# A change to a kernel

A Trainium2 kernel in Tile for eight cores. Each change is traced through the code before it is run; then its result is given, and at the end why.

## The inputs

From the reference program:

~~~python
kernel_name = 'mk_flamingo_gated_d2_seqx_r8_a7bb2d'
~~~

The reference program's inputs, by name, type and shape, before any split over the cores:

~~~text
x: bfloat16 [64, 64, 256]
ctx_2048: bfloat16 [64, 64, 256]
g_xattn: bfloat16 [2]
g_ffn: bfloat16 [2]
L0_xattn_q_w: bfloat16 [256, 2048]
L0_xattn_q_b: bfloat16 [2048]
L0_xattn_k_w: bfloat16 [256, 2048]
L0_xattn_k_b: bfloat16 [2048]
L0_xattn_v_w: bfloat16 [256, 2048]
L0_xattn_v_b: bfloat16 [2048]
L0_xattn_ki_w: bfloat16 [256, 2048]
L0_xattn_ki_b: bfloat16 [2048]
L0_xattn_vi_w: bfloat16 [256, 2048]
L0_xattn_vi_b: bfloat16 [2048]
L0_xattn_o_w: bfloat16 [2048, 256]
L0_xattn_o_b: bfloat16 [256]
L0_xattn_nq_s: bfloat16 [2048]
L0_xattn_nkt_s: bfloat16 [2048]
L0_xattn_nki_s: bfloat16 [2048]
L0_ffn_W: bfloat16 [256, 256]
L0_ffn_b: bfloat16 [256]
L0_ffn_lora_A: bfloat16 [8, 16, 256]
L0_ffn_lora_B: bfloat16 [8, 256, 16]
L0_ffn_gate_w: bfloat16 [8, 256]
L0_ffn_gate_b: bfloat16 [8]
L1_ffn_A: bfloat16 [8, 64, 256]
L1_ffn_Bw: bfloat16 [8, 256, 64]
L1_ffn_Wg: bfloat16 [8, 256]
~~~

## The kernel

This version passes the check below.

~~~python
from concourse import bass, mybir
from concourse.masks import make_identity
from concourse.kernels.custom_comms.mesh import tile_mesh_allreduce_device
ACT = mybir.ActivationFunctionType
ALU = mybir.AluOpType
AX = mybir.AxisListType
F32 = mybir.dt.float32
BF = mybir.dt.bfloat16
HF = mybir.dt.float16
CORES = ("core_a", "core_b", "hbm")
GROUPS = [list(range(8))]
def input_shard_spec():
    return {"x": (CORES, None, None), "ctx_2048": (CORES, None, None)}
def kernel(tc, ins, outs):
    nc = tc.nc
    out = outs[0]
    pid = nc.sync.partition_id()
    pidg = nc.gpsimd.partition_id()
    from contextlib import ExitStack
    with ExitStack() as es:
        cst = es.enter_context(tc.tile_pool(name="cst", bufs=1))
        wk2 = es.enter_context(tc.tile_pool(name="wk2", bufs=2))
        wk3 = es.enter_context(tc.tile_pool(name="wk3", bufs=3))
        ps = es.enter_context(tc.tile_pool(name="ps", bufs=8, space=bass.MemoryType.PSUM))
        turn = [0]
        def bank(dt=F32, tag=None, bufs=2):
            if tag is None:
                tag = "tl%d" % (turn[0] % 2)
                turn[0] += 1
            return ps.tile([128, 512 if dt == F32 else 1024], dt, name="bank", tag=tag, bufs=bufs)
        c_sb = cst.tile([128, 4, 258], BF, name="c_sb")
        x_sb = cst.tile([128, 4, 256], BF, name="x_sb")
        ksl = cst.tile([128, 2, 256], BF, name="ksl")
        qsl = cst.tile([128, 2, 256], BF, name="qsl")
        bsl = cst.tile([128, 2, 2], BF, name="bsl")
        W = lambda n: ins["L0_xattn_" + n].rearrange("(k p) n -> p k n", p=128)
        for dst, n in ((ksl, "ki_w"), (qsl, "q_w")):
            nc.sync.dma_start(out=dst[:], in_=ins["L0_xattn_" + n][:, bass.ds(pid * 256, 256)].rearrange("(k p) n -> p k n", p=128))
        nc.scalar.dma_start(out=x_sb[:], in_=ins["x"].rearrange("(t b) s d -> (b s) t d", b=2))
        nc.scalar.dma_start(out=c_sb[:, :, 0:256], in_=ins["ctx_2048"].rearrange("(t b) s d -> (b s) t d", b=2))
        for w, n in enumerate(("ki_b", "q_b")):
            nc.gpsimd.dma_start(out=bsl[:, w, :], in_=ins["L0_xattn_" + n][bass.ds(pidg * 256, 256)].rearrange("(k p) -> p k", p=128), allow_slow_non_contiguous=True)
        brow = cst.tile([80, 128], BF, name="brow")
        for i, n in enumerate(("q_b", "nq_s", "nki_s", "ki_b", "vi_b")):
            nc.gpsimd.dma_start(out=brow[16 * i : 16 * i + 16, :], in_=ins["L0_xattn_" + n].rearrange("(h d) -> h d", d=128))
        grow = cst.tile([1, 4], BF, name="grow")
        nc.gpsimd.dma_start(out=grow[:, 0:2], in_=ins["g_xattn"].rearrange("(a b) -> a b", a=1))
        nc.gpsimd.dma_start(out=grow[:, 2:4], in_=ins["g_ffn"].rearrange("(a b) -> a b", a=1))
        rows = cst.tile([1, 520], BF, name="rows")
        nc.gpsimd.dma_start(out=rows[:, 0:256], in_=ins["L0_ffn_b"].rearrange("(a b) -> a b", a=1))
        nc.gpsimd.dma_start(out=rows[:, 256:264], in_=ins["L0_ffn_gate_b"].rearrange("(a b) -> a b", a=1))
        nc.gpsimd.dma_start(out=rows[:, 264:520], in_=ins["L0_xattn_o_b"].rearrange("(a b) -> a b", a=1))
        wq = cst.tile([128, 2, 2048], BF, name="wq")
        wkk = cst.tile([128, 2, 2048], BF, name="wkk")
        wv = cst.tile([128, 2, 2048], BF, name="wv")
        wo = cst.tile([128, 16, 256], BF, name="wo")
        for dst, n in ((wq, "q_w"), (wv, "vi_w"), (wkk, "ki_w")):
            for c in range(2):
                cs = slice(1024 * c, 1024 * c + 1024)
                nc.sync.dma_start(out=dst[:, :, cs], in_=ins["L0_xattn_" + n][:, cs].rearrange("(k p) n -> p k n", p=128))
        nc.sync.dma_start(out=wo[:], in_=ins["L0_xattn_o_w"].rearrange("(h p) n -> p h n", p=128))
        fw = cst.tile([128, 2, 256], BF, name="fw")
        nc.sync.dma_start(out=fw[:], in_=ins["L0_ffn_W"].rearrange("(k p) n -> p k n", p=128))
        fa = cst.tile([128, 256], BF, name="fa")
        nc.sync.dma_start(out=fa[:], in_=ins["L0_ffn_lora_A"].rearrange("e r d -> (e r) d"))
        fb = cst.tile([128, 2, 8, 16], BF, name="fb")
        for k in range(2):
            nc.sync.dma_start(out=fb[:, k], in_=ins["L0_ffn_lora_B"][:, 128 * k : 128 * k + 128, :].rearrange("e o r -> o e r"))
        gw = cst.tile([16, 256], BF, name="gw")
        nc.gpsimd.dma_start(out=gw[0:8, :], in_=ins["L0_ffn_gate_w"][:, :])
        nc.gpsimd.dma_start(out=gw[8:16, :], in_=ins["L1_ffn_Wg"][:, :])
        ma = cst.tile([128, 4, 256], BF, name="ma")
        nc.sync.dma_start(out=ma[:], in_=ins["L1_ffn_A"].rearrange("e r d -> (e r) d").rearrange("(k p) d -> p k d", p=128))
        mb = cst.tile([128, 2, 8, 64], BF, name="mb")
        for k in range(2):
            nc.sync.dma_start(out=mb[:, k], in_=ins["L1_ffn_Bw"][:, 128 * k : 128 * k + 128, :].rearrange("e o r -> o e r"))
        idf = cst.tile([128, 128], F32, name="idf")
        idb = cst.tile([128, 128], BF, name="idb")
        onef = cst.tile([128, 128], F32, name="onef")
        oneb = cst.tile([1, 128], BF, name="oneb")
        make_identity(nc, idf[:])
        nc.vector.tensor_copy(idb[:], idf[:])
        nc.vector.memset(onef[:], 1.0)
        mhalf = cst.tile([128, 4], F32, name="mhalf")
        nc.vector.memset(mhalf[:], -0.5)
        nc.vector.memset(oneb[:], 1.0)
        nc.vector.memset(c_sb[:, :, 256:257], 2.0)
        idh = cst.tile([128, 128], HF, name="idh")
        nc.vector.tensor_copy(idh[:], idf[:])
        def tr(dst, src, k=128):
            nc.tensor.transpose(dst, src, (idh if src.dtype == HF else idb)[0:k, 0:k])
        gpart = cst.tile([128, 2, 2, 260], BF, name="gpart")
        gshard = cst.tile([16, 2, 2, 260], BF, name="gshard")
        gsum = cst.tile([128, 2, 2, 260], BF, name="gsum")
        nc.vector.memset(gpart[:, :, :, 256:260], 0.0)
        for w, sl in enumerate((ksl, qsl)):
            pt = bank(BF)
            wst = wk2.tile([128, 2, 258], BF, name="wst")
            for i in range(2):
                for k in range(2):
                    tr(pt[:, 256 * i + 128 * k : 256 * i + 128 * k + 128], sl[:, k, 128 * i : 128 * i + 128])
            nc.vector.tensor_copy(wst[:, :, 0:256], pt[:, 0:512].rearrange("p (i d) -> p i d", i=2))
            nc.vector.tensor_copy(wst[:, :, 256:257], bsl[:, w, :].unsqueeze(2))
            for dt in range(2):
                pg = bank()
                for i in range(2):
                    nc.tensor.matmul(pg[:, 0:257], lhsT=wst[:, i, 128 * dt : 128 * dt + 128], rhs=wst[:, i, 0:257], start=i == 0, stop=i == 1)
                nc.scalar.copy(gpart[:, w, dt, 0:257], pg[:, 0:257])
        fl = lambda a: a.rearrange("p a b c -> p (a b c)")
        tile_mesh_allreduce_device(tc, fl(gsum[:]), fl(gpart[:]), fl(gshard[:]), replica_groups=GROUPS)
        tg4 = cst.tile([1, 4], F32, name="tg4")
        nc.scalar.activation(tg4[:], grow[:], ACT.Tanh)
        pc = bank()
        nc.tensor.matmul(pc[:, 0:4], lhsT=onef[0:1, :], rhs=tg4[:], start=True, stop=True)
        tg = cst.tile([128, 4], F32, name="tg")
        nc.vector.tensor_copy(tg[:], pc[:, 0:4])
        htx1 = cst.tile([128, 1], F32, name="htx1")
        nc.vector.tensor_scalar(htx1[:], tg[:, 1:2], 0.5, None, op0=ALU.mult)
        tf1x4 = cst.tile([128, 1], F32, name="tf1x4")
        nc.vector.tensor_scalar(tf1x4[:], tg[:, 3:4], 4.0, None, op0=ALU.mult)
        pb = bank(BF)
        tr(pb[:, 0:80], brow[:], 80)
        bT = cst.tile([128, 5, 16], F32, name="bT")
        nc.vector.tensor_copy(bT[:].rearrange("p a b -> p (a b)"), pb[:, 0:80])
        vibT = cst.tile([128, 16], BF, name="vibT")
        nc.vector.tensor_copy(vibT[:], pb[:, 64:80])
        qsc = cst.tile([128, 16], F32, name="qsc")
        nc.vector.scalar_tensor_tensor(qsc[:], bT[:, 1, :], float(128.0**-0.5), bT[:, 2, :], op0=ALU.mult, op1=ALU.mult)
        qbs = cst.tile([128, 16], F32, name="qbs")
        nc.vector.tensor_mul(qbs[:], bT[:, 0, :], qsc[:])
        b2 = cst.tile([128, 2], F32, name="b2")
        junk16 = wk2.tile([128, 16], F32, name="junk16")
        for w, i in enumerate((3, 0)):
            nc.vector.scalar_tensor_tensor(junk16[:], bT[:, i, :], 1.0, bT[:, i, :], op0=ALU.mult, op1=ALU.mult, accum_out=b2[:, w : w + 1])
        pc2 = bank()
        nc.tensor.matmul(pc2[:, 0:2], lhsT=onef[:], rhs=b2[:], start=True, stop=True)
        bb = cst.tile([128, 2], F32, name="bb")
        nc.vector.tensor_scalar(bb[:], pc2[:, 0:2], 1.0 / 2048, 1e-6, op0=ALU.mult, op1=ALU.add)
        cT = cst.tile([128, 2, 512], BF, name="cT")
        for t in range(4):
            pt = bank(BF)
            for k in range(2):
                tr(pt[:, 128 * k : 128 * k + 128], c_sb[:, t, 128 * k : 128 * k + 128])
            nc.scalar.copy(cT[:, :, 128 * t : 128 * t + 128], pt[:, 0:256].rearrange("p (k n) -> p k n", k=2))
        def stats(src):
            st = wk3.tile([128, 6], F32, name="st")
            mv = wk3.tile([128, 2], F32, name="mv", bufs=6)
            rs = wk3.tile([128, 1], F32, name="rs", bufs=6)
            nc.vector.bn_stats(st[:], src)
            nc.vector.bn_aggr(mv[:], st[:])
            nc.vector.tensor_scalar(mv[:, 1:2], mv[:, 1:2], 1e-5, None, op0=ALU.add)
            nc.gpsimd.tensor_tensor(rs[:], mv[:, 1:2], mhalf[:, 0:1], op=ALU.pow)
            return mv, rs
        def layernorm(dst, src):
            mv, rs = stats(src)
            nc.vector.tensor_scalar(dst, src, mv[:, 0:1], rs[:], op0=ALU.subtract, op1=ALU.mult)
        xn = cst.tile([128, 4, 258], HF, name="xn")
        nc.vector.memset(xn[:, :, 256:257], 2.0)
        xT = cst.tile([128, 2, 512], HF, name="xT")
        for t in range(4):
            layernorm(xn[:, t, 0:256], x_sb[:, t, :])
            pt = bank(HF)
            for k in range(2):
                tr(pt[:, 128 * k : 128 * k + 128], xn[:, t, 128 * k : 128 * k + 128])
            nc.scalar.copy(xT[:, :, 128 * t : 128 * t + 128], pt[:, 0:256].rearrange("p (k n) -> p k n", k=2))
        qT = cst.tile([128, 16, 512], HF, name="qT")
        for h in range(16):
            pq = bank()
            for k in range(2):
                nc.tensor.matmul(pq[:], lhsT=wq[:, k, 128 * h : 128 * h + 128], rhs=xT[:, k, :], start=k == 0, stop=k == 1)
            nc.scalar.activation(qT[:, h, :], pq[:], ACT.Identity, bias=qbs[:, h : h + 1], scale=qsc[:, h : h + 1])
        v = cst.tile([128, 4, 2048], HF, name="v")
        for t in range(4):
            for c in range(4):
                pv = bank()
                for k in range(2):
                    nc.tensor.matmul(pv[:], lhsT=cT[:, k, 128 * t : 128 * t + 128], rhs=wv[:, k, 512 * c : 512 * c + 512], start=k == 0, stop=k == 1)
                (nc.vector.tensor_copy if c % 2 else nc.scalar.copy)(v[:, t, 512 * c : 512 * c + 512], pv[:])
        ssq = cst.tile([128, 2, 4], F32, name="ssq")
        rkq = cst.tile([128, 2, 4], F32, name="rkq")
        for w, (tT, ta) in enumerate(((cT, c_sb), (xT, xn))):
            for t in range(4):
                py = bank()
                for k in range(2):
                    nc.tensor.matmul(py[:, 0:257], lhsT=tT[:, k, 128 * t : 128 * t + 128], rhs=gsum[:, w, k, 0:257], start=k == 0, stop=k == 1)
                junk = wk2.tile([128, 257], BF, name="junk")
                nc.vector.scalar_tensor_tensor(junk[:], py[:, 0:257], 1.0, ta[:, t, 0:257], op0=ALU.mult, op1=ALU.mult, accum_out=ssq[:, w, t : t + 1])
            nc.vector.tensor_scalar(rkq[:, w, :], ssq[:, w, :], 1.0 / 2048, bb[:, w : w + 1], op0=ALU.mult, op1=ALU.add)
            nc.gpsimd.tensor_tensor(rkq[:, w, :], rkq[:, w, :], mhalf[:], op=ALU.pow)
        prk = bank()
        for t in range(4):
            dg = wk2.tile([128, 128], F32, name="dg")
            nc.vector.tensor_scalar(dg[:], idf[:], rkq[:, 0, t : t + 1], None, op0=ALU.mult)
            nc.tensor.matmul(prk[:, 128 * t : 128 * t + 128], lhsT=onef[:], rhs=dg[:], start=True, stop=True)
        rkb = cst.tile([128, 512], F32, name="rkb")
        nc.scalar.copy(rkb[:], prk[:])
        kT = cst.tile([128, 16, 512], HF, name="kT")
        for h in range(16):
            pk = bank()
            for k in range(2):
                nc.tensor.matmul(pk[:], lhsT=wkk[:, k, 128 * h : 128 * h + 128], rhs=cT[:, k, :], start=k == 0, stop=k == 1)
            nc.vector.scalar_tensor_tensor(kT[:, h, :], pk[:], bT[:, 3, h : h + 1], rkb[:], op0=ALU.add, op1=ALU.mult)
        pbias = bank()
        for h in range(16):
            nc.tensor.matmul(pbias[0:1, 0:256], lhsT=vibT[:, h : h + 1], rhs=wo[:, h, :], start=h == 0, stop=False)
        nc.tensor.matmul(pbias[0:1, 0:256], lhsT=oneb[:, 0:1], rhs=rows[:, 264:520], start=False, stop=True)
        obr = cst.tile([1, 256], F32, name="obr")
        nc.scalar.copy(obr[:], pbias[0:1, 0:256])
        pob = bank()
        nc.tensor.matmul(pob[:, 0:256], lhsT=onef[0:1, :], rhs=obr[:], start=True, stop=True)
        obt = cst.tile([128, 256], F32, name="obt")
        nc.vector.tensor_scalar(obt[:], pob[:, 0:256], tg[:, 0:1], None, op0=ALU.mult)
        pfb = bank()
        nc.tensor.matmul(pfb[:, 0:264], lhsT=oneb[:], rhs=rows[:, 0:264], start=True, stop=True)
        tfb = cst.tile([128, 256], F32, name="tfb")
        nc.vector.tensor_scalar(tfb[:], pfb[:, 0:256], tg[:, 2:3], None, op0=ALU.mult)
        gbb = cst.tile([128, 8], F32, name="gbb")
        nc.vector.tensor_copy(gbb[:], pfb[:, 256:264])
        negsel = cst.tile([8, 8, 64], BF, name="negsel")
        nc.vector.tensor_scalar(negsel[:], idf[0:8, 0:8].unsqueeze(2).broadcast_to([8, 8, 64]), -1.0, None, op0=ALU.mult)
        base = cst.tile([128, 4, 256], F32, name="base")
        rsc = cst.tile([128, 4], F32, name="rsc")
        nc.vector.reduce_sum(rsc[:], c_sb[:, :, 0:256], axis=AX.X)
        nc.vector.tensor_scalar(rsc[:], rsc[:], htx1[:], None, op0=ALU.mult)
        for t in range(4):
            nc.vector.scalar_tensor_tensor(base[:, t, :], x_sb[:, t, :], rsc[:, t : t + 1], obt[:], op0=ALU.add, op1=ALU.add)
        ffT = cst.tile([128, 2, 392], BF, name="ffT")
        bfT = cst.tile([128, 256], BF, name="bfT")
        gwT = cst.tile([128, 2, 8], BF, name="gwT")
        a1T = cst.tile([128, 2, 512], BF, name="a1T")
        b1T = cst.tile([128, 4, 256], BF, name="b1T")
        pt = bank(BF)
        for k in range(2):
            for o in range(2):
                tr(pt[:, 256 * k + 128 * o : 256 * k + 128 * o + 128], fw[:, o, 128 * k : 128 * k + 128])
            tr(pt[:, 512 + 128 * k : 640 + 128 * k], fa[:, 128 * k : 128 * k + 128])
            tr(pt[:, 768 + 128 * k : 896 + 128 * k], fb[:, k].rearrange("p e r -> p (e r)"))
        nc.scalar.copy(ffT[:, :, 0:256], pt[:, 0:512].rearrange("p (k n) -> p k n", k=2))
        nc.scalar.copy(ffT[:, :, 264:392], pt[:, 512:768].rearrange("p (k n) -> p k n", k=2))
        nc.scalar.copy(bfT[:], pt[:, 768:1024])
        pt = bank(BF)
        for k in range(2):
            tr(pt[:, 16 * k : 16 * k + 16], gw[:, 128 * k : 128 * k + 128], 16)
        nc.scalar.copy(ffT[:, :, 256:264], pt[:, 0:32].rearrange("p (k n) -> p k n", k=2)[:, :, 0:8])
        nc.scalar.copy(gwT[:], pt[:, 0:32].rearrange("p (k n) -> p k n", k=2)[:, :, 8:16])
        pt = bank(BF)
        for k in range(2):
            for e in range(4):
                tr(pt[:, 512 * k + 128 * e : 512 * k + 128 * e + 128], ma[:, e, 128 * k : 128 * k + 128])
        nc.vector.tensor_copy(a1T[:].rearrange("p k n -> p (k n)"), pt[:])
        pt = bank(BF)
        for e in range(4):
            for k in range(2):
                tr(pt[:, 256 * e + 128 * k : 256 * e + 128 * k + 128], mb[:, k, 2 * e : 2 * e + 2, :].rearrange("p e r -> p (e r)"))
        nc.vector.tensor_copy(b1T[:].rearrange("p k n -> p (k n)"), pt[:])
        x4 = cst.tile([128, 4, 256], BF, name="x4")
        every = cst.tile([128, 4, 8, 256], BF, name="every")
        outv = out.rearrange("(r t b) s d -> t (b s) r d", r=8, t=4)
        def transpose_pair(src, tag):
            hT = wk2.tile([128, 2, 128], HF, name="hT", bufs=3)
            pt = bank(HF, tag)
            for k in range(2):
                tr(pt[:, 128 * k : 128 * k + 128], src[:, 128 * k : 128 * k + 128])
            nc.scalar.copy(hT[:].rearrange("p k n -> p (k n)"), pt[:, 0:256])
            return hT
        pns = {}
        def softmax(t):
            T0 = 128 * t
            pn = wk2.tile([128, 16, 64], HF, name="pn")
            for g in range(2):
                sc = bank(F32, "at", 4)
                for h in range(8):
                    for b in range(2):
                        q = slice(T0 + 64 * b, T0 + 64 * b + 64)
                        nc.tensor.matmul(sc[64 * b : 64 * b + 64, 64 * h : 64 * h + 64], lhsT=qT[:, 8 * g + h, q], rhs=kT[:, 8 * g + h, q], start=h == 0, stop=False, skip_group_check=True)
                s3 = sc[:].rearrange("p (h l) -> p h l", h=8)
                mx = wk3.tile([128, 8], BF, name="mx")
                nc.vector.reduce_max(mx[:], s3, axis=AX.X)
                pmt = bank(BF, "at", 4)
                tr(pmt[0:8, 0:128], mx[:])
                mxT = wk3.tile([8, 128], BF, name="mxT")
                nc.scalar.copy(mxT[:], pmt[0:8, 0:128])
                nc.tensor.matmul(sc[:], lhsT=mxT[:], rhs=negsel[:].rearrange("p h l -> p (h l)"), start=False, stop=True, skip_group_check=True)
                pe = wk3.tile([128, 8, 64], HF, name="pe")
                nc.scalar.activation(pe[:], s3, ACT.Exp, scale=rkq[:, 1, t : t + 1])
                dn = wk3.tile([128, 8], F32, name="dn")
                nc.vector.reduce_sum(dn[:], pe[:], axis=AX.X)
                nc.vector.reciprocal(dn[:], dn[:])
                nc.gpsimd.tensor_tensor(pn[:, 8 * g : 8 * g + 8, :], pe[:], dn[:].unsqueeze(2).broadcast_to([128, 8, 64]), op=ALU.mult)
            pns[t] = pn
        x1s = {}
        def attend(t):
            pn = pns.pop(t)
            pT = wk2.tile([128, 16, 64], HF, name="pT")
            ptb = bank(HF, "at", 4)
            for b in range(2):
                q = slice(64 * b, 64 * b + 64)
                for h in range(16):
                    nc.tensor.transpose(ptb[q, 64 * h : 64 * h + 64], pn[q, h, :], idh[q, q])
            nc.scalar.copy(pT[:].rearrange("p h s -> p (h s)"), ptb[:])
            oT = wk2.tile([128, 16, 2, 64], HF, name="oT")
            for g in range(2):
                for b in range(2):
                    q = slice(64 * b, 64 * b + 64)
                    po = bank(F32, "at", 4)
                    for h in range(8):
                        hh = 128 * (8 * g + h)
                        nc.tensor.matmul(po[:, 64 * h : 64 * h + 64], lhsT=v[q, t, hh : hh + 128], rhs=pT[q, 8 * g + h, :], start=True, stop=True)
                    (nc.scalar.copy if b else nc.vector.tensor_copy)(oT[:, 8 * g : 8 * g + 8, b, :], po[:].rearrange("p (h s) -> p h s", h=8))
            pa = bank(F32, "at", 4)
            for h in range(16):
                nc.tensor.matmul(pa[:, 0:256], lhsT=oT[:, h].rearrange("p b s -> p (b s)"), rhs=wo[:, h, :], start=h == 0, stop=h == 15)
            x1 = wk2.tile([128, 256], F32, name="x1")
            nc.vector.scalar_tensor_tensor(x1[:], pa[:, 0:256], tg[:, 0:1], base[:, t, :], op0=ALU.mult, op1=ALU.add)
            x1s[t] = x1
        def tail(t):
            T0 = 128 * t
            tag = "tl%d" % (t % 2)
            x1 = x1s.pop(t)
            mv, rs = stats(x1[:])
            h0 = wk2.tile([128, 256], HF, name="h0")
            nc.vector.tensor_scalar(h0[:], x1[:], mv[:, 0:1], None, op0=ALU.subtract)
            x1b = wk2.tile([128, 256], F32, name="x1b")
            nc.gpsimd.tensor_add(x1b[:], x1[:], tfb[:])
            rs0 = wk2.tile([128, 1], F32, name="rs0")
            nc.gpsimd.tensor_mul(rs0[:], rs[:], tg[:, 2:3])
            hT = transpose_pair(h0, tag)
            py = bank(F32, tag)
            for k in range(2):
                nc.tensor.matmul(py[:, 0:392], lhsT=hT[:, k, :], rhs=ffT[:, k, :], start=k == 0, stop=False, skip_group_check=True)
            lg = wk2.tile([128, 8], F32, name="lg")
            nc.vector.scalar_tensor_tensor(lg[:], py[:, 256:264], rs[:], gbb[:], op0=ALU.mult, op1=ALU.add)
            m8 = wk2.tile([128, 8], F32, name="m8")
            nc.vector.max(m8[:], lg[:])
            nm = wk2.tile([128, 1], F32, name="nm")
            nc.vector.tensor_scalar(nm[:], m8[:, 0:1], -1.0, None, op0=ALU.mult)
            ge = wk2.tile([128, 8], F32, name="ge")
            nc.scalar.activation(ge[:], lg[:], ACT.Exp, bias=nm[:])
            gs = wk2.tile([128, 1], F32, name="gs")
            gm = wk2.tile([128, 8], F32, name="gm")
            nc.vector.scalar_tensor_tensor(gm[:], lg[:], m8[:, 1:2], ge[:], op0=ALU.is_ge, op1=ALU.mult, accum_out=gs[:])
            nc.vector.reciprocal(gs[:], gs[:])
            xa = wk2.tile([128, 8, 16], HF, name="xa")
            nc.vector.scalar_tensor_tensor(xa[:], py[:, 264:392].rearrange("p (e r) -> p e r", e=8), gs[:], gm[:].unsqueeze(2).broadcast_to([128, 8, 16]), op0=ALU.mult, op1=ALU.mult)
            pg = bank(HF, tag)
            tr(pg[:, 0:128], xa[:].rearrange("p e r -> p (e r)"))
            xaT = wk2.tile([128, 128], HF, name="xaT")
            nc.scalar.copy(xaT[:], pg[:, 0:128])
            nc.tensor.matmul(py[:, 0:256], lhsT=xaT[:], rhs=bfT[:], start=False, stop=True, skip_group_check=True)
            x2 = wk2.tile([128, 256], F32, name="x2")
            nc.vector.scalar_tensor_tensor(x2[:], py[:, 0:256], rs0[:], x1b[:], op0=ALU.mult, op1=ALU.add)
            h1 = wk2.tile([128, 256], HF, name="h1")
            layernorm(h1[:], x2[:])
            th = wk2.tile([128, 2, 2, 256], HF, name="th")
            for b in range(2):
                q = slice(64 * b, 64 * b + 64)
                pq = bank(F32, tag)
                for n in range(2):
                    nc.tensor.matmul(pq[:, 256 * n : 256 * n + 256], lhsT=h1[q, 128 * n : 128 * n + 128], rhs=c_sb[q, t, 0:256], start=True, stop=True)
                nc.scalar.activation(th[:, b].rearrange("p n m -> p (n m)"), pq[:], ACT.Tanh, scale=1.0 / 16)
            pz = bank(F32, tag)
            for b in range(2):
                q = slice(64 * b, 64 * b + 64)
                for n in range(2):
                    nc.tensor.matmul(pz[q, 0:256], lhsT=cT[:, n, T0 + 64 * b : T0 + 64 * b + 64], rhs=th[:, b, n, :], start=n == 0, stop=n == 1)
            x3 = wk2.tile([128, 256], F32, name="x3")
            nc.vector.scalar_tensor_tensor(x3[:], pz[:, 0:256], htx1[:], x2[:], op0=ALU.mult, op1=ALU.add)
            mv, rs = stats(x3[:])
            h2 = wk2.tile([128, 256], HF, name="h2")
            nc.vector.tensor_scalar(h2[:], x3[:], mv[:, 0:1], None, op0=ALU.subtract)
            hT2 = transpose_pair(h2, tag)
            rs1 = wk2.tile([128, 1], F32, name="rs1")
            nc.gpsimd.tensor_mul(rs1[:], rs[:], tf1x4[:])
            nrs = wk2.tile([128, 1], F32, name="nrs")
            nc.gpsimd.tensor_scalar(nrs[:], rs[:], -1.0, None, op0=ALU.mult)
            pl = bank(F32, tag)
            for k in range(2):
                nc.tensor.matmul(pl[:, 0:8], lhsT=hT2[:, k, :], rhs=gwT[:, k, :], start=k == 0, stop=k == 1)
            m2 = wk2.tile([128, 1], F32, name="m2")
            nc.vector.reduce_max(m2[:], pl[:, 0:8], axis=AX.X)
            mk = wk2.tile([128, 8], HF, name="mk")
            nc.vector.tensor_scalar(mk[:], pl[:, 0:8], m2[:], None, op0=ALU.is_ge)
            nm2 = wk2.tile([128, 1], F32, name="nm2")
            nc.vector.tensor_mul(nm2[:], m2[:], nrs[:])
            e2 = wk2.tile([128, 8], F32, name="e2")
            d2 = wk2.tile([128, 1], F32, name="d2")
            nc.scalar.activation(e2[:], pl[:, 0:8], ACT.Exp, bias=nm2[:], scale=rs[:], accum_out=d2[:])
            ph = bank(F32, tag)
            for k in range(2):
                nc.tensor.matmul(ph[:], lhsT=hT2[:, k, :], rhs=a1T[:, k, :], start=k == 0, stop=k == 1)
            hm = wk2.tile([128, 8, 64], HF, name="hm")
            nc.vector.tensor_mul(hm[:], ph[:].rearrange("p (e r) -> p e r", e=8), mk[:].unsqueeze(2).broadcast_to([128, 8, 64]))
            pw = bank(HF, tag)
            for e in range(4):
                tr(pw[:, 128 * e : 128 * e + 128], hm[:, 2 * e : 2 * e + 2, :].rearrange("p e r -> p (e r)"))
            hmT = wk2.tile([128, 4, 128], HF, name="hmT")
            nc.scalar.copy(hmT[:].rearrange("p e n -> p (e n)"), pw[:, 0:512])
            nc.vector.reciprocal(d2[:], d2[:])
            ysc = wk2.tile([128, 1], F32, name="ysc")
            nc.vector.tensor_mul(ysc[:], rs1[:], d2[:])
            pf = bank(F32, tag)
            for e in range(4):
                nc.tensor.matmul(pf[:, 0:256], lhsT=hmT[:, e, :], rhs=b1T[:, e, :], start=e == 0, stop=e == 3)
            nc.vector.scalar_tensor_tensor(x4[:, t], pf[:, 0:256], ysc[:], x3[:], op0=ALU.mult, op1=ALU.add)
        softmax(0)
        softmax(1)
        attend(0)
        softmax(2)
        attend(1)
        tail(0)
        softmax(3)
        attend(2)
        tail(1)
        attend(3)
        tail(2)
        tail(3)
        for t in range(4):
            with tc.collective(replica_groups=GROUPS, shared_outs=[every[:, t]], sems=1) as cc:
                (recv,) = cc.sems
                inc = cc.remote_dma_broadcast_einops(every[:, t], x4[:, t], remote_sem=recv, repeat="R p f -> S p R f")
                cc.wait_inc(recv, inc, acquire=[every[:, t]])
            nc.sync.dma_start(out=outv[t], in_=every[:, t])
~~~

## The check

Each version is built for the chip and then run in the instruction-level simulator with its race detector on. The run must end, and the outputs must be finite and agree with the reference within bounds. A version can fail by a data race, a semaphore race, a deadlock, NaN or inf, wrong values, a read of memory that it has not written, or a refusal by the build. The simulator fills memory that was never written with NaN and refuses most reads of bytes that still belong to an earlier tile. Tile gives a tile its slot at its first write; tiles of one tag take their slots in the order in which the code first writes them, while other ready work may be reordered; a deadlock over slots is found when the kernel is built.

## Change 1, to the kernel above

~~~diff
--- before.py
+++ after.py
@@ -28,65 +28,47 @@
                 tag = "tl%d" % (turn[0] % 2)
                 turn[0] += 1
             return ps.tile([128, 512 if dt == F32 else 1024], dt, name="bank", tag=tag, bufs=bufs)
+        idf = cst.tile([128, 128], F32, name="idf")
+        idb = cst.tile([128, 128], BF, name="idb")
+        idh = cst.tile([128, 128], HF, name="idh")
+        make_identity(nc, idf[:])
+        nc.vector.tensor_copy(idb[:], idf[:])
+        nc.vector.tensor_copy(idh[:], idf[:])
         c_sb = cst.tile([128, 4, 258], BF, name="c_sb")
         x_sb = cst.tile([128, 4, 256], BF, name="x_sb")
         ksl = cst.tile([128, 2, 256], BF, name="ksl")
         qsl = cst.tile([128, 2, 256], BF, name="qsl")
         bsl = cst.tile([128, 2, 2], BF, name="bsl")
-        W = lambda n: ins["L0_xattn_" + n].rearrange("(k p) n -> p k n", p=128)
+        cz = cst.tile([128, 4, 2, 256], BF, name="cz")
+        nc.scalar.dma_start(out=c_sb[:, :, 0:256], in_=ins["ctx_2048"].rearrange("(t b) s d -> (b s) t d", b=2))
+        nc.scalar.dma_start(out=x_sb[:], in_=ins["x"].rearrange("(t b) s d -> (b s) t d", b=2))
         for dst, n in ((ksl, "ki_w"), (qsl, "q_w")):
             nc.sync.dma_start(out=dst[:], in_=ins["L0_xattn_" + n][:, bass.ds(pid * 256, 256)].rearrange("(k p) n -> p k n", p=128))
-        nc.scalar.dma_start(out=x_sb[:], in_=ins["x"].rearrange("(t b) s d -> (b s) t d", b=2))
-        nc.scalar.dma_start(out=c_sb[:, :, 0:256], in_=ins["ctx_2048"].rearrange("(t b) s d -> (b s) t d", b=2))
         for w, n in enumerate(("ki_b", "q_b")):
-            nc.gpsimd.dma_start(out=bsl[:, w, :], in_=ins["L0_xattn_" + n][bass.ds(pidg * 256, 256)].rearrange("(k p) -> p k", p=128), allow_slow_non_contiguous=True)
-        brow = cst.tile([80, 128], BF, name="brow")
-        for i, n in enumerate(("q_b", "nq_s", "nki_s", "ki_b", "vi_b")):
-            nc.gpsimd.dma_start(out=brow[16 * i : 16 * i + 16, :], in_=ins["L0_xattn_" + n].rearrange("(h d) -> h d", d=128))
-        grow = cst.tile([1, 4], BF, name="grow")
-        nc.gpsimd.dma_start(out=grow[:, 0:2], in_=ins["g_xattn"].rearrange("(a b) -> a b", a=1))
-        nc.gpsimd.dma_start(out=grow[:, 2:4], in_=ins["g_ffn"].rearrange("(a b) -> a b", a=1))
-        rows = cst.tile([1, 520], BF, name="rows")
-        nc.gpsimd.dma_start(out=rows[:, 0:256], in_=ins["L0_ffn_b"].rearrange("(a b) -> a b", a=1))
-        nc.gpsimd.dma_start(out=rows[:, 256:264], in_=ins["L0_ffn_gate_b"].rearrange("(a b) -> a b", a=1))
-        nc.gpsimd.dma_start(out=rows[:, 264:520], in_=ins["L0_xattn_o_b"].rearrange("(a b) -> a b", a=1))
+            nc.sync.dma_start(out=bsl[:, w, :], in_=ins["L0_xattn_" + n][bass.ds(pid * 256, 256)].rearrange("(k p) -> p k", p=128), allow_slow_non_contiguous=True)
         wq = cst.tile([128, 2, 2048], BF, name="wq")
         wkk = cst.tile([128, 2, 2048], BF, name="wkk")
         wv = cst.tile([128, 2, 2048], BF, name="wv")
         wo = cst.tile([128, 16, 256], BF, name="wo")
-        for dst, n in ((wq, "q_w"), (wv, "vi_w"), (wkk, "ki_w")):
+        def load2048(dst, n):
             for c in range(2):
                 cs = slice(1024 * c, 1024 * c + 1024)
                 nc.sync.dma_start(out=dst[:, :, cs], in_=ins["L0_xattn_" + n][:, cs].rearrange("(k p) n -> p k n", p=128))
-        nc.sync.dma_start(out=wo[:], in_=ins["L0_xattn_o_w"].rearrange("(h p) n -> p h n", p=128))
-        fw = cst.tile([128, 2, 256], BF, name="fw")
-        nc.sync.dma_start(out=fw[:], in_=ins["L0_ffn_W"].rearrange("(k p) n -> p k n", p=128))
-        fa = cst.tile([128, 256], BF, name="fa")
-        nc.sync.dma_start(out=fa[:], in_=ins["L0_ffn_lora_A"].rearrange("e r d -> (e r) d"))
-        fb = cst.tile([128, 2, 8, 16], BF, name="fb")
-        for k in range(2):
-            nc.sync.dma_start(out=fb[:, k], in_=ins["L0_ffn_lora_B"][:, 128 * k : 128 * k + 128, :].rearrange("e o r -> o e r"))
-        gw = cst.tile([16, 256], BF, name="gw")
-        nc.gpsimd.dma_start(out=gw[0:8, :], in_=ins["L0_ffn_gate_w"][:, :])
-        nc.gpsimd.dma_start(out=gw[8:16, :], in_=ins["L1_ffn_Wg"][:, :])
-        ma = cst.tile([128, 4, 256], BF, name="ma")
-        nc.sync.dma_start(out=ma[:], in_=ins["L1_ffn_A"].rearrange("e r d -> (e r) d").rearrange("(k p) d -> p k d", p=128))
-        mb = cst.tile([128, 2, 8, 64], BF, name="mb")
-        for k in range(2):
-            nc.sync.dma_start(out=mb[:, k], in_=ins["L1_ffn_Bw"][:, 128 * k : 128 * k + 128, :].rearrange("e o r -> o e r"))
-        idf = cst.tile([128, 128], F32, name="idf")
-        idb = cst.tile([128, 128], BF, name="idb")
+        load2048(wv, "vi_w")
+        load2048(wq, "q_w")
+        brow = cst.tile([80, 128], BF, name="brow")
+        for i, n in enumerate(("q_b", "nq_s", "nki_s", "ki_b", "vi_b")):
+            nc.scalar.dma_start(out=brow[16 * i : 16 * i + 16, :], in_=ins["L0_xattn_" + n].rearrange("(h d) -> h d", d=128))
+        grow = cst.tile([1, 4], BF, name="grow")
+        nc.gpsimd.dma_start(out=grow[:, 0:2], in_=ins["g_xattn"].rearrange("(a b) -> a b", a=1))
+        nc.gpsimd.dma_start(out=grow[:, 2:4], in_=ins["g_ffn"].rearrange("(a b) -> a b", a=1))
         onef = cst.tile([128, 128], F32, name="onef")
         oneb = cst.tile([1, 128], BF, name="oneb")
-        make_identity(nc, idf[:])
-        nc.vector.tensor_copy(idb[:], idf[:])
         nc.vector.memset(onef[:], 1.0)
         mhalf = cst.tile([128, 4], F32, name="mhalf")
         nc.vector.memset(mhalf[:], -0.5)
         nc.vector.memset(oneb[:], 1.0)
         nc.vector.memset(c_sb[:, :, 256:257], 2.0)
-        idh = cst.tile([128, 128], HF, name="idh")
-        nc.vector.tensor_copy(idh[:], idf[:])
         def tr(dst, src, k=128):
             nc.tensor.transpose(dst, src, (idh if src.dtype == HF else idb)[0:k, 0:k])
         gpart = cst.tile([128, 2, 2, 260], BF, name="gpart")
@@ -108,6 +90,48 @@
                 nc.scalar.copy(gpart[:, w, dt, 0:257], pg[:, 0:257])
         fl = lambda a: a.rearrange("p a b c -> p (a b c)")
         tile_mesh_allreduce_device(tc, fl(gsum[:]), fl(gpart[:]), fl(gshard[:]), replica_groups=GROUPS)
+        nc.vector.tensor_copy(wkk[0:1, 0, 0:1], gpart[0:1, 1, 1, 0:1])
+        load2048(wkk, "ki_w")
+        nc.sync.dma_start(out=wo[:], in_=ins["L0_xattn_o_w"].rearrange("(h p) n -> p h n", p=128))
+        fw = cst.tile([128, 2, 256], BF, name="fw")
+        nc.sync.dma_start(out=fw[:], in_=ins["L0_ffn_W"].rearrange("(k p) n -> p k n", p=128))
+        fa = cst.tile([128, 256], BF, name="fa")
+        nc.sync.dma_start(out=fa[:], in_=ins["L0_ffn_lora_A"].rearrange("e r d -> (e r) d"))
+        fb = cst.tile([128, 2, 8, 16], BF, name="fb")
+        for k in range(2):
+            nc.sync.dma_start(out=fb[:, k], in_=ins["L0_ffn_lora_B"][:, 128 * k : 128 * k + 128, :].rearrange("e o r -> o e r"))
+        gw = cst.tile([16, 256], BF, name="gw")
+        nc.sync.dma_start(out=gw[0:8, :], in_=ins["L0_ffn_gate_w"][:, :])
+        nc.sync.dma_start(out=gw[8:16, :], in_=ins["L1_ffn_Wg"][:, :])
+        rows = cst.tile([1, 520], BF, name="rows")
+        nc.sync.dma_start(out=rows[:, 0:256], in_=ins["L0_ffn_b"].rearrange("(a b) -> a b", a=1))
+        nc.sync.dma_start(out=rows[:, 256:264], in_=ins["L0_ffn_gate_b"].rearrange("(a b) -> a b", a=1))
+        nc.sync.dma_start(out=rows[:, 264:520], in_=ins["L0_xattn_o_b"].rearrange("(a b) -> a b", a=1))
+        ma = cst.tile([128, 4, 256], BF, name="ma")
+        nc.sync.dma_start(out=ma[:], in_=ins["L1_ffn_A"].rearrange("e r d -> (e r) d").rearrange("(k p) d -> p k d", p=128))
+        mb = cst.tile([128, 2, 8, 64], BF, name="mb")
+        for k in range(2):
+            nc.sync.dma_start(out=mb[:, k], in_=ins["L1_ffn_Bw"][:, 128 * k : 128 * k + 128, :].rearrange("e o r -> o e r"))
+        for b in range(2):
+            nc.sync.dma_start(out=cz[64 * b : 64 * b + 64, :, b, :], in_=ins["ctx_2048"].rearrange("(t b) s d -> b s t d", b=2)[b])
+        qz = cst.tile([128, 16, 4, 256], HF, name="qz")
+        qz4 = qz[:].rearrange("p h t (c s) -> p (h t) c s", s=64)
+        for h in range(0, 64, 16):
+            nc.vector.memset(qz4[:, h : h + 16, 1:3, :], 0.0)
+        cTz = cst.tile([128, 2, 4, 256], BF, name="cTz")
+        nc.gpsimd.memset(cTz[:].rearrange("p n t (c s) -> p (n t) c s", s=64)[:, :, 1:3, :], 0.0)
+        for b in range(2):
+            nc.gpsimd.memset(cz[64 * (1 - b) : 64 * (1 - b) + 64, :, b, :], 0.0)
+        pnz = [cst.tile([128, 16, 128], HF, name="pnz%d" % i) for i in range(2)]
+        for p in pnz:
+            for b in range(2):
+                nc.gpsimd.memset(p[64 * b : 64 * b + 64, :, 64 * (1 - b) : 64 * (1 - b) + 64], 0.0)
+        mxz = [cst.tile([128, 128], BF, name="mxz%d" % i) for i in range(3)]
+        for m in mxz:
+            nc.gpsimd.memset(m[:], 0.0)
+        negsel = cst.tile([128, 8, 64], BF, name="negsel")
+        nc.gpsimd.memset(negsel[:], 0.0)
+        nc.vector.tensor_scalar(negsel[0:8], idf[0:8, 0:8].unsqueeze(2).broadcast_to([8, 8, 64]), -1.0, None, op0=ALU.mult)
         tg4 = cst.tile([1, 4], F32, name="tg4")
         nc.scalar.activation(tg4[:], grow[:], ACT.Tanh)
         pc = bank()
@@ -142,6 +166,15 @@
             for k in range(2):
                 tr(pt[:, 128 * k : 128 * k + 128], c_sb[:, t, 128 * k : 128 * k + 128])
             nc.scalar.copy(cT[:, :, 128 * t : 128 * t + 128], pt[:, 0:256].rearrange("p (k n) -> p k n", k=2))
+        for n in range(2):
+            nc.gpsimd.tensor_copy(cTz[:, n].rearrange("p t (c s) -> p t c s", s=64)[:, :, 0:4:3, :], cT[:, n].rearrange("p (t b s) -> p t b s", t=4, b=2))
+        v = cst.tile([128, 4, 2048], HF, name="v")
+        for t in range(4):
+            for c in range(4):
+                pv = bank()
+                for k in range(2):
+                    nc.tensor.matmul(pv[:], lhsT=cT[:, k, 128 * t : 128 * t + 128], rhs=wv[:, k, 512 * c : 512 * c + 512], start=k == 0, stop=k == 1)
+                (nc.vector.tensor_copy if c % 2 else nc.scalar.copy)(v[:, t, 512 * c : 512 * c + 512], pv[:])
         def stats(src):
             st = wk3.tile([128, 6], F32, name="st")
             mv = wk3.tile([128, 2], F32, name="mv", bufs=6)
@@ -163,19 +196,16 @@
             for k in range(2):
                 tr(pt[:, 128 * k : 128 * k + 128], xn[:, t, 128 * k : 128 * k + 128])
             nc.scalar.copy(xT[:, :, 128 * t : 128 * t + 128], pt[:, 0:256].rearrange("p (k n) -> p k n", k=2))
-        qT = cst.tile([128, 16, 512], HF, name="qT")
         for h in range(16):
             pq = bank()
             for k in range(2):
                 nc.tensor.matmul(pq[:], lhsT=wq[:, k, 128 * h : 128 * h + 128], rhs=xT[:, k, :], start=k == 0, stop=k == 1)
-            nc.scalar.activation(qT[:, h, :], pq[:], ACT.Identity, bias=qbs[:, h : h + 1], scale=qsc[:, h : h + 1])
-        v = cst.tile([128, 4, 2048], HF, name="v")
-        for t in range(4):
-            for c in range(4):
-                pv = bank()
-                for k in range(2):
-                    nc.tensor.matmul(pv[:], lhsT=cT[:, k, 128 * t : 128 * t + 128], rhs=wv[:, k, 512 * c : 512 * c + 512], start=k == 0, stop=k == 1)
-                (nc.vector.tensor_copy if c % 2 else nc.scalar.copy)(v[:, t, 512 * c : 512 * c + 512], pv[:])
+            dst = qz[:, h].rearrange("p t (c s) -> p t c s", s=64)[:, :, 0:4:3, :]
+            src = pq[:].rearrange("p (t b s) -> p t b s", t=4, b=2)
+            if h % 3 == 2:
+                nc.vector.tensor_scalar(dst, src, qsc[:, h : h + 1], qbs[:, h : h + 1], op0=ALU.mult, op1=ALU.add)
+            else:
+                nc.scalar.activation(dst, src, ACT.Identity, bias=qbs[:, h : h + 1], scale=qsc[:, h : h + 1])
         ssq = cst.tile([128, 2, 4], F32, name="ssq")
         rkq = cst.tile([128, 2, 4], F32, name="rkq")
         for w, (tT, ta) in enumerate(((cT, c_sb), (xT, xn))):
@@ -199,7 +229,12 @@
             pk = bank()
             for k in range(2):
                 nc.tensor.matmul(pk[:], lhsT=wkk[:, k, 128 * h : 128 * h + 128], rhs=cT[:, k, :], start=k == 0, stop=k == 1)
-            nc.vector.scalar_tensor_tensor(kT[:, h, :], pk[:], bT[:, 3, h : h + 1], rkb[:], op0=ALU.add, op1=ALU.mult)
+            if h % 3 == 1:
+                kb = wk2.tile([128, 512], F32, name="kb")
+                nc.scalar.activation(kb[:], pk[:], ACT.Identity, bias=bT[:, 3, h : h + 1])
+                nc.gpsimd.tensor_mul(kT[:, h, :], kb[:], rkb[:])
+            else:
+                nc.vector.scalar_tensor_tensor(kT[:, h, :], pk[:], bT[:, 3, h : h + 1], rkb[:], op0=ALU.add, op1=ALU.mult)
         pbias = bank()
         for h in range(16):
             nc.tensor.matmul(pbias[0:1, 0:256], lhsT=vibT[:, h : h + 1], rhs=wo[:, h, :], start=h == 0, stop=False)
@@ -216,8 +251,6 @@
         nc.vector.tensor_scalar(tfb[:], pfb[:, 0:256], tg[:, 2:3], None, op0=ALU.mult)
         gbb = cst.tile([128, 8], F32, name="gbb")
         nc.vector.tensor_copy(gbb[:], pfb[:, 256:264])
-        negsel = cst.tile([8, 8, 64], BF, name="negsel")
-        nc.vector.tensor_scalar(negsel[:], idf[0:8, 0:8].unsqueeze(2).broadcast_to([8, 8, 64]), -1.0, None, op0=ALU.mult)
         base = cst.tile([128, 4, 256], F32, name="base")
         rsc = cst.tile([128, 4], F32, name="rsc")
         nc.vector.reduce_sum(rsc[:], c_sb[:, :, 0:256], axis=AX.X)
@@ -263,63 +296,69 @@
                 tr(pt[:, 128 * k : 128 * k + 128], src[:, 128 * k : 128 * k + 128])
             nc.scalar.copy(hT[:].rearrange("p k n -> p (k n)"), pt[:, 0:256])
             return hT
-        pns = {}
-        def softmax(t):
+        def scores(t, g):
             T0 = 128 * t
-            pn = wk2.tile([128, 16, 64], HF, name="pn")
-            for g in range(2):
-                sc = bank(F32, "at", 4)
-                for h in range(8):
-                    for b in range(2):
-                        q = slice(T0 + 64 * b, T0 + 64 * b + 64)
-                        nc.tensor.matmul(sc[64 * b : 64 * b + 64, 64 * h : 64 * h + 64], lhsT=qT[:, 8 * g + h, q], rhs=kT[:, 8 * g + h, q], start=h == 0, stop=False, skip_group_check=True)
-                s3 = sc[:].rearrange("p (h l) -> p h l", h=8)
-                mx = wk3.tile([128, 8], BF, name="mx")
-                nc.vector.reduce_max(mx[:], s3, axis=AX.X)
-                pmt = bank(BF, "at", 4)
-                tr(pmt[0:8, 0:128], mx[:])
-                mxT = wk3.tile([8, 128], BF, name="mxT")
-                nc.scalar.copy(mxT[:], pmt[0:8, 0:128])
-                nc.tensor.matmul(sc[:], lhsT=mxT[:], rhs=negsel[:].rearrange("p h l -> p (h l)"), start=False, stop=True, skip_group_check=True)
-                pe = wk3.tile([128, 8, 64], HF, name="pe")
-                nc.scalar.activation(pe[:], s3, ACT.Exp, scale=rkq[:, 1, t : t + 1])
-                dn = wk3.tile([128, 8], F32, name="dn")
-                nc.vector.reduce_sum(dn[:], pe[:], axis=AX.X)
-                nc.vector.reciprocal(dn[:], dn[:])
-                nc.gpsimd.tensor_tensor(pn[:, 8 * g : 8 * g + 8, :], pe[:], dn[:].unsqueeze(2).broadcast_to([128, 8, 64]), op=ALU.mult)
-            pns[t] = pn
+            sc = bank(F32, "at", 4)
+            for h in range(8):
+                for b in range(2):
+                    nc.tensor.matmul(sc[:, 64 * h : 64 * h + 64], lhsT=qz[:, 8 * g + h, t, 128 * b : 128 * b + 128], rhs=kT[:, 8 * g + h, T0 + 64 * b : T0 + 64 * b + 64], start=h == 0 and b == 0, stop=False, skip_group_check=True)
+            s3 = sc[:].rearrange("p (h l) -> p h l", h=8)
+            mx = mxz[(2 * t + g) % 3]
+            nc.vector.reduce_max(mx[:, 0:8], s3, axis=AX.X)
+            pmt = bank(BF, "at", 4)
+            tr(pmt[:, 0:128], mx[:])
+            mxT = wk3.tile([128, 128], BF, name="mxT")
+            nc.scalar.copy(mxT[:], pmt[:, 0:128])
+            nc.tensor.matmul(sc[:], lhsT=mxT[:], rhs=negsel[:].rearrange("p h l -> p (h l)"), start=False, stop=True, skip_group_check=True)
+            pe = wk3.tile([128, 8, 64], HF, name="pe")
+            nc.scalar.activation(pe[:], s3, ACT.Exp, scale=rkq[:, 1, t : t + 1])
+            dn = wk3.tile([128, 8], F32, name="dn")
+            nc.vector.reduce_sum(dn[:], pe[:], axis=AX.X)
+            nc.vector.reciprocal(dn[:], dn[:])
+            for b in range(2):
+                q = slice(64 * b, 64 * b + 64)
+                nc.gpsimd.tensor_tensor(pnz[t % 2][q, 8 * g : 8 * g + 8, q], pe[q], dn[q].unsqueeze(2).broadcast_to([64, 8, 64]), op=ALU.mult)
         x1s = {}
         def attend(t):
-            pn = pns.pop(t)
-            pT = wk2.tile([128, 16, 64], HF, name="pT")
-            ptb = bank(HF, "at", 4)
-            for b in range(2):
-                q = slice(64 * b, 64 * b + 64)
-                for h in range(16):
-                    nc.tensor.transpose(ptb[q, 64 * h : 64 * h + 64], pn[q, h, :], idh[q, q])
-            nc.scalar.copy(pT[:].rearrange("p h s -> p (h s)"), ptb[:])
-            oT = wk2.tile([128, 16, 2, 64], HF, name="oT")
+            pn = pnz[t % 2]
+            oT = wk2.tile([128, 16, 128], HF, name="oT")
             for g in range(2):
-                for b in range(2):
-                    q = slice(64 * b, 64 * b + 64)
+                ptb = bank(HF, "at", 4)
+                for h in range(8):
+                    tr(ptb[:, 128 * h : 128 * h + 128], pn[:, 8 * g + h, :])
+                pT = wk2.tile([128, 8, 128], HF, name="pT")
+                (nc.vector.tensor_copy if g else nc.scalar.copy)(pT[:].rearrange("p h s -> p (h s)"), ptb[:])
+                for f in range(2):
                     po = bank(F32, "at", 4)
-                    for h in range(8):
-                        hh = 128 * (8 * g + h)
-                        nc.tensor.matmul(po[:, 64 * h : 64 * h + 64], lhsT=v[q, t, hh : hh + 128], rhs=pT[q, 8 * g + h, :], start=True, stop=True)
-                    (nc.scalar.copy if b else nc.vector.tensor_copy)(oT[:, 8 * g : 8 * g + 8, b, :], po[:].rearrange("p (h s) -> p h s", h=8))
+                    for h in range(4):
+                        hh = 8 * g + 4 * f + h
+                        nc.tensor.matmul(po[:, 128 * h : 128 * h + 128], lhsT=v[:, t, 128 * hh : 128 * hh + 128], rhs=pT[:, 4 * f + h, :], start=True, stop=True)
+                    (nc.scalar.copy if f else nc.vector.tensor_copy)(oT[:, 8 * g + 4 * f : 8 * g + 4 * f + 4, :].rearrange("p h s -> p (h s)"), po[:])
             pa = bank(F32, "at", 4)
             for h in range(16):
-                nc.tensor.matmul(pa[:, 0:256], lhsT=oT[:, h].rearrange("p b s -> p (b s)"), rhs=wo[:, h, :], start=h == 0, stop=h == 15)
+                nc.tensor.matmul(pa[:, 0:256], lhsT=oT[:, h, :], rhs=wo[:, h, :], start=h == 0, stop=h == 15)
             x1 = wk2.tile([128, 256], F32, name="x1")
-            nc.vector.scalar_tensor_tensor(x1[:], pa[:, 0:256], tg[:, 0:1], base[:, t, :], op0=ALU.mult, op1=ALU.add)
-            x1s[t] = x1
+            s1 = wk2.tile([128, 1], F32, name="s1")
+            nc.vector.scalar_tensor_tensor(x1[:], pa[:, 0:256], tg[:, 0:1], base[:, t, :], op0=ALU.mult, op1=ALU.add, accum_out=s1[:])
+            x1s[t] = x1, s1
+        def center(x, sm):
+            nmu = wk3.tile([128, 2], F32, name="nmu", bufs=6)
+            nc.vector.tensor_scalar(nmu[:, 0:1], sm[:], -1.0 / 256, None, op0=ALU.mult)
+            nc.vector.tensor_scalar(nmu[:, 1:2], sm[:], -1.0 / 4096, None, op0=ALU.mult)
+            sq = wk2.tile([128, 256], BF, name="sq")
+            var = wk3.tile([128, 1], F32, name="var", bufs=6)
+            nc.scalar.activation(sq[:], x[:], ACT.Square, bias=nmu[:, 1:2], scale=1.0 / 16, accum_out=var[:])
+            rs = wk3.tile([128, 1], F32, name="rs", bufs=6)
+            nc.gpsimd.tensor_scalar(var[:], var[:], 1e-5, None, op0=ALU.add)
+            nc.gpsimd.tensor_tensor(rs[:], var[:], mhalf[:, 0:1], op=ALU.pow)
+            return nmu[:, 0:1], rs
         def tail(t):
             T0 = 128 * t
             tag = "tl%d" % (t % 2)
-            x1 = x1s.pop(t)
-            mv, rs = stats(x1[:])
+            x1, s1 = x1s.pop(t)
+            nmu, rs = center(x1, s1)
             h0 = wk2.tile([128, 256], HF, name="h0")
-            nc.vector.tensor_scalar(h0[:], x1[:], mv[:, 0:1], None, op0=ALU.subtract)
+            nc.vector.tensor_scalar(h0[:], x1[:], nmu, None, op0=ALU.add)
             x1b = wk2.tile([128, 256], F32, name="x1b")
             nc.gpsimd.tensor_add(x1b[:], x1[:], tfb[:])
             rs0 = wk2.tile([128, 1], F32, name="rs0")
@@ -348,26 +387,26 @@
             nc.scalar.copy(xaT[:], pg[:, 0:128])
             nc.tensor.matmul(py[:, 0:256], lhsT=xaT[:], rhs=bfT[:], start=False, stop=True, skip_group_check=True)
             x2 = wk2.tile([128, 256], F32, name="x2")
-            nc.vector.scalar_tensor_tensor(x2[:], py[:, 0:256], rs0[:], x1b[:], op0=ALU.mult, op1=ALU.add)
+            s2 = wk2.tile([128, 1], F32, name="s2")
+            nc.vector.scalar_tensor_tensor(x2[:], py[:, 0:256], rs0[:], x1b[:], op0=ALU.mult, op1=ALU.add, accum_out=s2[:])
             h1 = wk2.tile([128, 256], HF, name="h1")
-            layernorm(h1[:], x2[:])
-            th = wk2.tile([128, 2, 2, 256], HF, name="th")
-            for b in range(2):
-                q = slice(64 * b, 64 * b + 64)
+            nmu, rs = center(x2, s2)
+            nc.vector.tensor_scalar(h1[:], x2[:], nmu, rs[:], op0=ALU.add, op1=ALU.mult)
+            th = wk2.tile([128, 2, 512], HF, name="th")
+            for n in range(2):
                 pq = bank(F32, tag)
-                for n in range(2):
-                    nc.tensor.matmul(pq[:, 256 * n : 256 * n + 256], lhsT=h1[q, 128 * n : 128 * n + 128], rhs=c_sb[q, t, 0:256], start=True, stop=True)
-                nc.scalar.activation(th[:, b].rearrange("p n m -> p (n m)"), pq[:], ACT.Tanh, scale=1.0 / 16)
+                nc.tensor.matmul(pq[:], lhsT=h1[:, 128 * n : 128 * n + 128], rhs=cz[:, t].rearrange("p b m -> p (b m)"), start=True, stop=True)
+                nc.scalar.activation(th[:, n, :], pq[:], ACT.Tanh, scale=1.0 / 16)
             pz = bank(F32, tag)
-            for b in range(2):
-                q = slice(64 * b, 64 * b + 64)
-                for n in range(2):
-                    nc.tensor.matmul(pz[q, 0:256], lhsT=cT[:, n, T0 + 64 * b : T0 + 64 * b + 64], rhs=th[:, b, n, :], start=n == 0, stop=n == 1)
+            for n in range(2):
+                for b in range(2):
+                    nc.tensor.matmul(pz[:, 0:256], lhsT=cTz[:, n, t, 128 * b : 128 * b + 128], rhs=th[:, n, 256 * b : 256 * b + 256], start=n == 0 and b == 0, stop=n == 1 and b == 1)
             x3 = wk2.tile([128, 256], F32, name="x3")
-            nc.vector.scalar_tensor_tensor(x3[:], pz[:, 0:256], htx1[:], x2[:], op0=ALU.mult, op1=ALU.add)
-            mv, rs = stats(x3[:])
+            s3 = wk2.tile([128, 1], F32, name="s3")
+            nc.vector.scalar_tensor_tensor(x3[:], pz[:, 0:256], htx1[:], x2[:], op0=ALU.mult, op1=ALU.add, accum_out=s3[:])
+            nmu, rs = center(x3, s3)
             h2 = wk2.tile([128, 256], HF, name="h2")
-            nc.vector.tensor_scalar(h2[:], x3[:], mv[:, 0:1], None, op0=ALU.subtract)
+            nc.vector.tensor_scalar(h2[:], x3[:], nmu, None, op0=ALU.add)
             hT2 = transpose_pair(h2, tag)
             rs1 = wk2.tile([128, 1], F32, name="rs1")
             nc.gpsimd.tensor_mul(rs1[:], rs[:], tf1x4[:])
@@ -402,6 +441,9 @@
             for e in range(4):
                 nc.tensor.matmul(pf[:, 0:256], lhsT=hmT[:, e, :], rhs=b1T[:, e, :], start=e == 0, stop=e == 3)
             nc.vector.scalar_tensor_tensor(x4[:, t], pf[:, 0:256], ysc[:], x3[:], op0=ALU.mult, op1=ALU.add)
+        def softmax(t):
+            scores(t, 0)
+            scores(t, 1)
         softmax(0)
         softmax(1)
         attend(0)
~~~

### Trace

1. The hunks, in order.
   - Setup: `idf`, `idb`, `idh` move to the top. New `cz` [128,4,2,256] BF. `bsl` loads go to sync, `brow` to scalar, `W` goes away, and `wkk`, `wo` and later loads move below the allreduce.
   - After the allreduce: a one-element copy into `wkk` from `gpart`, then the late loads, then new `qz`, `cTz`, `pnz0/1`, `mxz0..2` and a 128-row `negsel`, with memsets.
   - `cTz` copies; `v` is built earlier; `qT` becomes `qz`.
   - `kT`: every third head goes through new `kb` on scalar and gpsimd.
   - The old `negsel` is removed.
   - `scores`, `attend`: zero-padded full-width matmuls, tag "at", 4 banks; `pn` goes away, `pT` is [128,8,128], `oT` [128,16,128].
   - `center` replaces `stats` in `tail`, with `accum_out` sums; `th` is [128,2,512]; `pq` and `pz` use `cz` and `cTz`; `softmax` wraps `scores`.

2. Early loads. `bsl` uses `pid`, from `nc.sync.partition_id()`, on a sync DMA, so the register belongs to that engine. `cz[64*b : 64*b+64, :, b, :]` is [64,4,256]; the source `"b s t d"[b]` is [64,4,256]. Shapes agree. `W` and `pidg` have no remaining use.

3. The copy `wkk[0:1, 0, 0:1]` from `gpart[0:1, 1, 1, 0:1]`: `gpart` was written by `nc.scalar.copy(gpart[:, w, dt, 0:257]...)` at w=1, dt=1. The following DMA overwrites the element as a tracked WAW. The value in `wkk` is therefore the weight, as needed.

4. Does `qz` hold everything that is read? Per (h,t) there are 256 columns, c=0..3 of 64. `qz4` has 64 rows, and h=0,16,32,48 zero c=1,2 in all of them. The projection writes `0:4:3`, c=0 and 3. Slice b=0 is columns 0..127, data then zero; b=1 is 128..255, zero then data. Every byte has a writer. `cTz` follows the same pattern with gpsimd memset and copy, all in SBUF.

5. Does the accumulation in `sc` hold? First matmul h=0,b=0 has `start`; the Trainium skill's PSUM page says this clears the bank's bits for the written quadrants. h=0,b=1 accumulates on columns 0..63. h=1,b=0 finds clear bits and overwrites, then b=1 adds. h=7 ends at column 511. The max matmul adds over all 512. Row halves receive the other batch's product with zeros, so sums are right.

6. `mx` is `mxz[(2*t+g)%3]`: 0,1,2,0,1,2,0,1 over the eight calls. Columns 8..127 stay zero from the memset, 0..7 are rewritten each time. The transpose gives rows 8..127 zero, and `negsel[8:]` is zero, so the 128-row contraction equals the 8-row one. Zero times zero adds nothing. Reuse is WAR tracked by tile.

7. `pnz`: for b=0 the memset covers partitions 0..63, columns 64..127; for b=1 partitions 64..127, columns 0..63. The gpsimd multiply writes the diagonal halves. `softmax(2)` is issued after `attend(0)`, which reads `pnz0`; `softmax(3)` after `attend(1)`. No unread contents are lost. In `attend`, `ptb` takes 8×128 HF = 2048 bytes, one bank; `po` takes 4×128 F32 = 2048 bytes. `hh` spans 0..15.

8. `center`: scale 1/16 and bias -sum/4096 give (x-mean)/16; squares sum to the variance. `nmu` is -sum/256 and is added. Pow remains on gpsimd in SBUF. In `tail`, `pq` with `cz` is 512 columns: batch b's block is nonzero only in its own partitions. `pz` starts once at n=0,b=0 and sums four products; each row gets its own batch only. Values agree with the old form.

9. PSUM: "at" 4 banks, "tl0" 2, "tl1" 2, total 8. Unchanged.

10. SBUF growth is large, so does the total fit? `cst`, bytes per partition: `idf`/`idb`/`idh` 1024; `c_sb` 2064; `x_sb` 2048; `ksl`+`qsl` 2048; `cz` 4096; `wq`,`wkk`,`wv`,`wo` 32768; `brow`,`onef`,`oneb` 1024; `gpart`,`gshard`,`gsum` 6240; `fw`,`fa`,`fb`,`gw` 2560; `rows` 1040; `ma`+`mb` 4096; `qz` 16×4×256×2 = 32768; `cTz` 4096; `pnz` 8192; `mxz` 768; `negsel` 1024; `cT` 2048; `v` 16384; `xn`+`xT` 4112; `kT` 16384; `rkb` 2048; `obr`,`obt`,`tfb` 3072; `base` 4096; `ffT`,`bfT`,`a1T`,`b1T` 6176; `x4` 2048; `every` 16384. Sum: 178608, before small tiles and padding.

11. `wk2` at two slots unless stated: `wst` 2064, `junk` 1028, `dg` 1024, `kb` 4096, `hT` ×3 1536, `pT` 4096, `oT` 8192, `x1`,`x1b`,`x2`,`x3` 8192, `sq` 1024, `h0`,`h1`,`h2` 3072, `xa`+`xaT` 1024, `th` 4096, `hm`+`hmT` 4096. Sum: 43540. `wk3`: `pe` 3072, `mxT` 768; sum 3840. Total 178608 + 43540 + 3840 = 225988, about 220.7 KiB, with small tiles still to add.

12. The limit: the Trainium skill's SBUF page gives 224 KiB active less 16 KiB of descriptor scratch, about 208 KiB = 212992 bytes. The excess is 12996 bytes or more. Does anything share? All three pools are entered in one `ExitStack` and stay open to the end, and each name has its own slots. Staging inside the allreduce could only add.

13. Cross-check on the passing version: remove `cz` 4096, `cTz` 4096, `pnz` 8192, `mxz` 768, `kb` 4096, `sq` 1024, half of `qz` 16384, and 512 of `mxT` growth is small; add `pn` 4096. That leaves roughly 191000 bytes, inside 212992. The sum is consistent with the earlier pass, and the growth of about 35 KB crosses the line.

14. Weighing: the data paths close, with correct zeros and ordering. The space total exceeds the usable partition on every schedule and is met at the build, before any run. The remaining doubt is whether the builder really withholds the 16 KiB, since the sum stays just under 224 KiB. The forecast is a refusal for lack of SBUF.

Verdict before the run: the build refuses it (chance of passing: 20 in 100).

### Result

The version was refused by the build.

~~~text
ValueError: Not enough space for pool "wk2" with 43.875 kb per partition, max_allocated=0 in MemoryType.SB. There was 32.46875 kb per partition left
Pool allocated at kernel.py:28
~~~

## Trying a fix

Steps 10 to 12 found it: "wk2" asks 43.875 kb where 32.46875 are left, and `wk3` needs about 4.7 more. A repair must free some 16.1 kb. Dead projection weights and `kb` can lend slots without shortening any buffer ring.

~~~diff
--- before.py
+++ after.py
@@ -47,7 +47,7 @@
         for w, n in enumerate(("ki_b", "q_b")):
             nc.sync.dma_start(out=bsl[:, w, :], in_=ins["L0_xattn_" + n][bass.ds(pid * 256, 256)].rearrange("(k p) -> p k", p=128), allow_slow_non_contiguous=True)
-        wq = cst.tile([128, 2, 2048], BF, name="wq")
-        wkk = cst.tile([128, 2, 2048], BF, name="wkk")
-        wv = cst.tile([128, 2, 2048], BF, name="wv")
+        wq = cst.tile([128, 2, 2048], BF, name="wq", tag="wq")
+        wkk = cst.tile([128, 2, 2048], BF, name="wkk", tag="wkk")
+        wv = cst.tile([128, 2, 2048], BF, name="wv", tag="wv")
         wo = cst.tile([128, 16, 256], BF, name="wo")
         def load2048(dst, n):
@@ -225,5 +225,5 @@
         rkb = cst.tile([128, 512], F32, name="rkb")
         nc.scalar.copy(rkb[:], prk[:])
-        kT = cst.tile([128, 16, 512], HF, name="kT")
+        kT = [cst.tile([128, 8, 512], HF, name="kT%d" % i, tag=("wv", "wq")[i]) for i in range(2)]
         for h in range(16):
             pk = bank()
@@ -231,9 +231,9 @@
                 nc.tensor.matmul(pk[:], lhsT=wkk[:, k, 128 * h : 128 * h + 128], rhs=cT[:, k, :], start=k == 0, stop=k == 1)
             if h % 3 == 1:
-                kb = wk2.tile([128, 512], F32, name="kb")
+                kb = wk2.tile([128, 512], F32, name="kb", tag="pT")
                 nc.scalar.activation(kb[:], pk[:], ACT.Identity, bias=bT[:, 3, h : h + 1])
-                nc.gpsimd.tensor_mul(kT[:, h, :], kb[:], rkb[:])
+                nc.gpsimd.tensor_mul(kT[h // 8][:, h % 8, :], kb[:], rkb[:])
             else:
-                nc.vector.scalar_tensor_tensor(kT[:, h, :], pk[:], bT[:, 3, h : h + 1], rkb[:], op0=ALU.add, op1=ALU.mult)
+                nc.vector.scalar_tensor_tensor(kT[h // 8][:, h % 8, :], pk[:], bT[:, 3, h : h + 1], rkb[:], op0=ALU.add, op1=ALU.mult)
         pbias = bank()
         for h in range(16):
@@ -252,5 +252,5 @@
         gbb = cst.tile([128, 8], F32, name="gbb")
         nc.vector.tensor_copy(gbb[:], pfb[:, 256:264])
-        base = cst.tile([128, 4, 256], F32, name="base")
+        base = cst.tile([128, 4, 256], F32, name="base", tag="wkk")
         rsc = cst.tile([128, 4], F32, name="rsc")
         nc.vector.reduce_sum(rsc[:], c_sb[:, :, 0:256], axis=AX.X)
@@ -302,5 +302,5 @@
             for h in range(8):
                 for b in range(2):
-                    nc.tensor.matmul(sc[:, 64 * h : 64 * h + 64], lhsT=qz[:, 8 * g + h, t, 128 * b : 128 * b + 128], rhs=kT[:, 8 * g + h, T0 + 64 * b : T0 + 64 * b + 64], start=h == 0 and b == 0, stop=False, skip_group_check=True)
+                    nc.tensor.matmul(sc[:, 64 * h : 64 * h + 64], lhsT=qz[:, 8 * g + h, t, 128 * b : 128 * b + 128], rhs=kT[g][:, h, T0 + 64 * b : T0 + 64 * b + 64], start=h == 0 and b == 0, stop=False, skip_group_check=True)
             s3 = sc[:].rearrange("p (h l) -> p h l", h=8)
             mx = mxz[(2 * t + g) % 3]
@@ -327,5 +327,5 @@
                 for h in range(8):
                     tr(ptb[:, 128 * h : 128 * h + 128], pn[:, 8 * g + h, :])
-                pT = wk2.tile([128, 8, 128], HF, name="pT")
+                pT = wk2.tile([128, 8, 128], HF, name="pT", tag="pT")
                 (nc.vector.tensor_copy if g else nc.scalar.copy)(pT[:].rearrange("p h s -> p (h s)"), ptb[:])
                 for f in range(2):
~~~

The two `kT` halves fill the slots of `wv` and `wq`, saving 16 kb; `base` in the slot of `wkk` and `kb` in that of `pT` save 4 each. About 8 kb should remain after `wk3`. Each borrower is first written after the last code line that reads its lender, so no slot cycle is expected. The new waits are local. A fault in the padded attention, hidden by the refusal, is the larger remaining risk. Chance of passing: 77 in 100.

The patched version passed the check.

The run confirms that the shared slots fit and that the padded attention, never run before, agrees with the reference; it was not run on a chip. It does not show the forecast's 8 kb of spare room. The patch cures the fault and keeps the whole change. It gives up overlap: `base` now waits for the last read of `wkk`, the `kT` halves for `wv` and `wq`. The forecast's "Each borrower is first written after the last code line that reads its lender" is false for `kb`: the `kT` loop writes and reads `kb` before `attend` first writes `pT`, so it is `pT` that waits.

## Why change 1 failed

The slots of all SBUF pools open together must fit in the SBUF bytes that a partition has left; the Trainium skill's SBUF page gives about 208 KiB. Before the change the larger tiles came to about 191428 bytes and fitted with `every` already among them. The change grew them by 34560, of which 16384 is `qz` being twice the size of `qT`, and no two names shared a slot.

On a chip. The build refuses this version, so no program exists and nothing reaches a chip.

The trace in hindsight. The forecast was right, for the right cause. Steps 10 to 12 decided it; their sums recount to 178608, 43540, 3840 and 225988, and the excess to 12996.

Step 13 is false in "512 of `mxT` growth is small": `mxT` was `[8, 128]` BF and is `[128, 128]` BF, 256 bytes per partition both times, so its growth is 0. The net growth is 34560 and the passing estimate 191428, so the conclusion stands.

The refusal settles step 14's doubt whether the 16 KiB is withheld: 33248 bytes left beside at least 178608 in `cst` agrees with a limit near 208 KiB, not 224. The failing version never ran the data paths of steps 2 to 8; the patched version did, with `kT` split in two, and passed.

To carry over. When a change widens or adds tiles in SBUF pools that stay open together, add up all these pools per partition in bytes, the widest tile of each tag times its slots, against about 208 KiB. A tile with fewer partitions saves nothing per partition.
